# A change to a kernel

A Trainium2 kernel in raw Bass. Each change is traced through the code before it is run; then its result is given, and at the end why.

## The inputs

The reference program's inputs, by name, type and shape:

~~~text
x: float32 [16, 100, 256]
ctx_1024: float32 [16, 361, 256]
L0_xattn_Wq: float32 [256, 256]
L0_xattn_bq: float32 [256]
L0_xattn_Wk: float32 [256, 256]
L0_xattn_bk: float32 [256]
L0_xattn_Wv: float32 [256, 256]
L0_xattn_bv: float32 [256]
L0_xattn_Wo: float32 [256, 256]
L0_xattn_bo: float32 [256]
L0_ffn_gate_w: float32 [32, 256]
L0_ffn_gate_bias: float32 [32]
L0_ffn_w_gate: float32 [32, 128, 256]
L0_ffn_w_up: float32 [32, 128, 256]
L0_ffn_w_down: float32 [32, 256, 128]
L0_ffn_sh_gate: float32 [256, 256]
L0_ffn_sh_up: float32 [256, 256]
L0_ffn_sh_down: float32 [256, 256]
~~~

## The kernel

This version passes the check below. Parts that the changes do not touch are left out, as marked.

~~~python
from contextlib import ExitStack
import concourse.bass as bass
from concourse import mybir
ALU = mybir.AluOpType
ACT = mybir.ActivationFunctionType
AX = mybir.AxisListType
F32 = mybir.dt.float32
F32R = mybir.dt.float32r
BF16 = mybir.dt.bfloat16
P = 128
D = 256
KC = D // P
NB = 16
S = 100
NG = 4
BG = NB // NG
TG = BG * S
T = NB * S
NH = 16
DH = D // NH
HC = NH // KC
QUADS = NH // 4
VW = DH + 2
VX = VW + DH
KQ_DMAS = HC + 1
NE = 32
NX = NE + 2
FI = 128
NGRP = 8
EPG = NE // NGRP
TOPG = 4
EPS = 1e-5
ROUTE_SCALE = 2.5
HALVES = 2
CPH = 2
STEPS = NX * CPH
CST = P + TG + BG
MASKED = -1e30
TAKEN = -3e38
NOWHERE = -2e38
WEIGHT_ORDER = (1, 2, 0, 3)
RING = (4, 5, 5, 4)
def block_kernel(nc, x, ctx_t, w_attn, w_gate_t, col_bias, row_bias, gate_bias, w_exp, consts, out_t):
    comb = nc.dram_tensor("combine_rows", (NX, T), F32).ap()
    with ExitStack() as top:
        sem = lambda name: top.enter_context(nc.semaphore(name))
        keep = lambda name, shape, dt=F32: top.enter_context(nc.sbuf_tensor(name, shape, dt))
        ps = top.enter_context(nc.psum_tensor("ps", [P, 8, 512], F32))
        proj_part = ExitStack()
        tmp = lambda name, shape, dt=F32: proj_part.enter_context(nc.sbuf_tensor(name, shape, dt))
# ... lines 51 to 60 left out
        rstd = tmp("rstd", [S, BG])
        proj_part.close()
        x1t_all = keep("x1t_all", [P, KC, T])
        h_hi_all = keep("h_hi_all", [P, KC, T], F32R)
        h_lo_all = keep("h_lo_all", [P, KC, T], F32R)
        w_raw = keep("w_raw", [P, 2, 3 * D])
        cst = keep("cst", [P, CST])
        gb = keep("gb", [S, NE])
        part = ExitStack()
        tmp = lambda name, shape, dt=F32: part.enter_context(nc.sbuf_tensor(name, shape, dt))
# ... lines 71 to 76 left out
        wa_hi = tmp("wa_hi", [P, 4, KC, D], F32R)
        wa_lo = tmp("wa_lo", [P, 4, KC, D], F32R)
        wg = tmp("wg", [P, KC, NE])
        wg_hi = tmp("wg_hi", [P, KC, NE], F32R)
        wg_lo = tmp("wg_lo", [P, KC, NE], F32R)
        cb_qk = tmp("cb_qk", [P, 2, KC])
        rb_vo = tmp("rb_vo", [S, 2, D])
        half_rows = tmp("half_rows", [2 * NG, TG])
# ... lines 85 to 90 left out
        loop = lambda name, shape, dt=F32: pass_part.enter_context(nc.sbuf_tensor(name, shape, dt))
# ... lines 92 to 119 left out
        wsum = tmp("wsum", [S, 2, NB])
        comb_t = tmp("comb_t", [NE, T])
        part.close()
        w_hi = keep("w_hi", [P, 2, 3 * D], F32R)
        w_lo = keep("w_lo", [P, 2, 3 * D], F32R)
        cw = keep("cw", [P, 2, CPH * TG])
        act = keep("act", [P, 4, TG])
        a_hi = keep("a_hi", [P, 4, TG], F32R)
        a_lo = keep("a_lo", [P, 4, TG], F32R)
        y_out = keep("y_out", [P, 4, TG])
        zero_b = keep("zero_b", [P, TG], BF16)
        const_in = sem("const_in"); weight_in = [sem(f"weight_in{i}") for i in range(4)]; gate_in = sem("gate_in"); bias_in = sem("bias_in")
# ... lines 132 to 148 left out
        proj_psum = sem("proj_psum"); x1_ready = sem("x1_ready")
        st2_done = sem("st2_done"); mv2_done = sem("mv2_done"); var2_ready = sem("var2_ready")
        rstd2_ready = sem("rstd2_ready"); h1_ready = sem("h1_ready")
        ht_psum = sem("ht_psum"); h_hi_ready = sem("h_hi_ready"); h_lo_ready = sem("h_lo_ready"); x1t_ready = sem("x1t_ready")
        lt_psum = sem("lt_psum"); lt_ready = sem("lt_ready"); logit_psum = sem("logit_psum"); tanh_ready = sem("tanh_ready")
        step = sem("routing_step"); cmb_ready = sem("cmb_ready")
        cmbt_psum = sem("cmbt_psum"); cmbt_ready = sem("cmbt_ready"); cmb_out = sem("cmb_out")
        wr_in = [sem(f"wr_in{i}") for i in range(2)]; wd_in = [sem(f"wd_in{i}") for i in range(2)]; cw_in = [sem(f"cw_in{i}") for i in range(2)]
        gu_hi = sem("gu_hi"); gu_lo = sem("gu_lo"); dn_hi = sem("dn_hi"); dn_lo = sem("dn_lo")
        gu_psum = sem("gu_psum"); tanh_e = sem("tanh_e"); opened = sem("opened"); gated = sem("gated"); weighted = sem("weighted")
        a_hi_ready = sem("a_hi_ready"); a_lo_ready = sem("a_lo_ready"); down_done = sem("down_done")
        zero_ready = sem("zero_ready"); y_ready = sem("y_ready"); y_stored = sem("y_stored")
        block = top.enter_context(nc.Block())
        f = lambda ap: ap.bitcast(F32)
        def wait_alone(eng, semaphore, value, met, met_value):
            value = value if isinstance(value, int) else eng.snap(eng.to_reg(value))
            eng.wait_ge(met, met_value)
            eng.wait_ge(semaphore, value)
        def each_batch(eng, work):
            work(0, 0, 0)
            with eng.Fori(0, NG - 1) as g:
                for i in range(1, 5):
                    work(4 * g + i, i % 4, g + i // 4)
            for B in range(NB - 3, NB):
                work(B, B % 4, B // 4)
        last_batch = lambda B: isinstance(B, int) and B == NB - 1
        batch_cols = lambda B: bass.ds(B * S, S)
# ... lines 176 to 179 left out
        def _(sp):
            def rows_load(g):
                sp.dma_start(x_g[:], x[:, bass.ds(g * BG, BG), :]).then_inc(x_in, 16)
            def context_load(g):
                sp.dma_start(ctx_f[:], ctx_t[:, :, bass.ds(g * TG, TG)]).then_inc(ctx_in, 16)
# ... lines 185 to 226 left out
            def gate_up_load(e, slot):
                sp.dma_start(w_raw[:, slot, 0:2 * D],
                             w_exp[bass.ds(e, 1), :, 0:2 * D].rearrange("o p n -> p (o n)")).then_inc(wr_in[slot], 16)
            def down_load(e, slot):
                sp.dma_start(w_raw[:, slot, 2 * D:],
                             w_exp[bass.ds(e, 1), :, 2 * D:].rearrange("o p n -> p (o n)")).then_inc(wd_in[slot], 16)
            def combine_loads(h, e, slot):
                row = comb[bass.ds(e, 1), h * CPH * TG:(h + 1) * CPH * TG]
                sp.dma_start(cw[:, slot, :], row.to_broadcast([P, CPH * TG])).then_inc(cw_in[slot], 16)
            for slot in range(2):
                gate_up_load(slot, slot)
# ... lines 238 to 241 left out
            sp.wait_ge(cmbt_ready, 2)
            sp.dma_start(comb[NX - NE:NX, :], comb_t[:]).then_inc(cmb_out, 16)
            sp.wait_ge(cmb_out, 16)
            def pair_loads(h, e):
                for slot in range(2):
                    E = h * NX + e + slot
                    wait_alone(sp, gu_lo, E - 1, half_ready, 1)
                    gate_up_load(e + slot, slot)
                    wait_alone(sp, dn_lo, E - 1, half_ready, 1)
                    down_load(e + slot, slot)
                    wait_alone(sp, weighted, CPH * (E - 1), half_ready, 1)
                    combine_loads(h, e + slot, slot)
            def output_stores(h):
                for c in range(CPH):
                    for m in range(KC):
                        sp.wait_ge(y_ready, (h * CPH + c) * KC + m + 1)
                        sp.dma_start(out_t[m * P:(m + 1) * P, (h * CPH + c) * TG:(h * CPH + c + 1) * TG],
                                     y_out[:, c * KC + m, :]).then_inc(y_stored, 16)
# ... lines 260 to 265 left out
            output_stores(1)
            sp.wait_ge(y_stored, 16 * HALVES * 4)
        @block.gpsimd
        def _(pool):
            for s in range(2):
                pool.memset(f(k_blocks[:, s]), 0.0).then_inc(blocks_zeroed, 1)
            pool.memset(half_rows[:], 0.5).then_inc(half_ready, 1)
            pool.memset(pad_f[:, :, :, 0:1], 1.0).then_inc(v_pad, 1)
            pool.memset(pad_f[:, :, :, 1:2], 0.0).then_inc(v_pad, 1)
            pool.wait_ge(v_pad, 2)
            pool.tensor_copy(v_s[:, :, :, DH:VW], pad_f[:]).then_inc(v_pad, 1)
            pool.wait_ge(const_in, 16)
            with pool.Fori(0, NG) as g:
                pool.wait_ge(var_ready, g + 1)
                pool.tensor_tensor(rstd[:], ve[:], minus_half, ALU.pow).then_inc(rstd_ready, 1)
                pool.wait_ge(ctx_hi_ready, g + 1)
                pool.tensor_tensor(ctx_lo[:], ctx_f[:], f(ctx_hi[:]), ALU.subtract).then_inc(ctx_lo_ready, 1)
            def v_low(B, s):
                pool.wait_ge(v_hi_ready, B + 1)
                pool.tensor_tensor(v_s[:, s, :, VW:VX], v_all[:, bass.ds(B, 1), :].rearrange("p o (h d) -> p (o h) d", d=DH),
                                   f(v_s[:, s, :, 0:DH]), ALU.subtract).then_inc(v_lo_ready, 1)
            def second_rstd(B):
                pool.wait_ge(var2_ready, B + 1)
                pool.tensor_tensor(rstd2[:], ve2[:], minus_half[:, 0:1], ALU.pow).then_inc(rstd2_ready, 1)
            def batch(B, j, turns):
                pool.wait_ge(xr_in[j], 16 * (turns + 1))
                pool.tensor_tensor(x_r[:, j, :], x_r[:, j, :], rb_vo[:, 1, :], ALU.add).then_inc(xr_ready, 1)
                if not (isinstance(B, int) and B == 0):
                    second_rstd(B - 1)
                if not last_batch(B):
                    v_low(B + 1, (j + 1) % 2)
            pool.wait_ge(bias_in, 48)
            v_low(0, 0)
            each_batch(pool, batch)
            second_rstd(NB - 1)
            attention_over(pool)
            pool.memset(zero_b[:], 0.0).then_inc(zero_ready, 1)
            def weigh(N, s, E, new_expert):
                if new_expert:
                    pool.wait_ge(cw_in[(s // 2) % 2], 16 * E)
                pool.wait_ge(gated, N + 1)
                pool.tensor_tensor(act[:, s, :], act[:, s, :], cw[:, (s // 2) % 2, (s % 2) * TG:(s % 2 + 1) * TG],
                                   ALU.mult).then_inc(weighted, 1)
            with pool.Fori(0, HALVES * STEPS // 4) as p:
                for s in range(4):
                    weigh(4 * p + s, s, p + 1, s % 2 == 0)
        @block.scalar
        def _(a):
            def context(g):
                a.wait_ge(ctx_in, 16 * (g + 1))
                a.activation(ctx_hi[:], ctx_f[:], ACT.Copy).then_inc(ctx_hi_ready, 1)
            def projections(g):
                cols = bass.ds(g * TG, TG)
                a.wait_ge(xt_psum, g + 1)
                a.activation(xt_hi[:], ps[:, 2:2 + KC, 0:TG], ACT.Copy).then_inc(xt_hi_ready, 1)
                for m in range(KC):
                    a.wait_ge(k_psum, KC * g + m + 1)
# ... lines 323 to 332 left out
            for i in WEIGHT_ORDER:
                a.wait_ge(weight_in[i], 16)
                a.activation(wa_hi[:, i, :, :], wa[:, i, :, :], ACT.Copy).then_inc(w_hi_ready, 1)
            a.wait_ge(gate_in, 16)
            a.activation(wg_hi[:], wg[:], ACT.Copy).then_inc(w_hi_ready, 1)
            a.wait_ge(const_in, 16)
            a.activation(ident_b[:], cst[0:S, 0:S], ACT.Copy).then_inc(const_cast, 1)
            a.activation(mask_b[:], mask_f[0:S, :], ACT.Copy).then_inc(const_cast, 1)
            a.wait_ge(bias_in, 48)
            with a.Fori(0, NG - 1) as g:
                projections(g)
            projections(NG - 1)
            def v_high(B, s):
                a.activation(v_s[:, s, :, 0:DH], v_all[:, bass.ds(B, 1), :].rearrange("p o (h d) -> p (o h) d", d=DH),
                             ACT.Copy).then_inc(v_hi_ready, 1)
            def exps(B, j, quad):
                a.wait_ge(nm_ready, 2 * B + quad // 2 + 1)
# ... lines 350 to 352 left out
            def high_part(B, b):
                a.wait_ge(pt_psum, QUADS * B + b + 1)
                a.activation(pt_hi[:, b % 2, :], ps[0:S, RING[b], 0:TG], ACT.Copy).then_inc(pt_hi_ready, 1)
            def o_high(B):
                a.wait_ge(ot_psum, B + 1)
                a.activation(ot_hi[:], ps[:, 7, 8 * VX:8 * VX + KC * S].rearrange("p (k q) -> p k q", k=KC),
                             ACT.Copy).then_inc(ot_hi_ready, 1)
            def norm_out(B):
                a.wait_ge(ht_psum, B + 1)
                a.activation(h_hi_all[:, :, batch_cols(B)], ps[:, 5, 0:KC * S].rearrange("p (k q) -> p k q", k=KC),
                             ACT.Copy).then_inc(h_hi_ready, 1)
                a.activation(x1t_all[:, :, batch_cols(B)], ps[:, 5, KC * S:2 * KC * S].rearrange("p (k q) -> p k q", k=KC),
                             ACT.Copy).then_inc(x1t_ready, 1)
            def batch(B, j, turns):
                first = isinstance(B, int) and B == 0
                more = not last_batch(B)
                high_part(B, 0)
                if not first:
                    o_high(B - 1)
                high_part(B, 1)
                if not first:
                    exps(B, j, 3)
                if more:
                    exps(B + 1, j + 1, 0)
                high_part(B, 2)
                high_part(B, 3)
                if more:
                    v_high(B + 1, (j + 1) % 2)
                    exps(B + 1, j + 1, 1)
                    exps(B + 1, j + 1, 2)
                if not first:
                    norm_out(B - 1)
# ... lines 385 to 391 left out
            for c in range(NG):
                a.wait_ge(lt_psum, c + 1)
                a.activation(logit_t[:, c * TG:(c + 1) * TG], ps[0:NE, c, 0:TG], ACT.Copy).then_inc(lt_ready, 1)
            a.wait_ge(logit_psum, 1)
            a.activation(rt[:, 0, :], ps[0:S, 4, :], ACT.Tanh, scale=0.5).then_inc(tanh_ready, 1)
            def split_gu(loaded, slot):
                a.wait_ge(wr_in[slot], 16 * loaded)
                a.activation(w_hi[:, slot, 0:2 * D], w_raw[:, slot, 0:2 * D], ACT.Copy).then_inc(gu_hi, 1)
            def split_dn(loaded, slot):
                a.wait_ge(wd_in[slot], 16 * loaded)
                a.activation(w_hi[:, slot, 2 * D:], w_raw[:, slot, 2 * D:], ACT.Copy).then_inc(dn_hi, 1)
            def lead(N, s, pair):
                a.wait_ge(gu_psum, N + 1)
                a.activation(act[:, s, :], ps[:, 4 + 2 * (s % 2), 0:TG], ACT.Tanh, scale=0.5).then_inc(tanh_e, 1)
            def split(N, s, pair):
                if s % 2 == 1:
                    split_dn(pair + 1, s // 2)
                elif not (isinstance(N, int) and N // 2 + 1 >= HALVES * NX):
                    split_gu(pair + 1 + s // 2, (s // 2 + 1) % 2)
            def lag(N, s):
                a.wait_ge(weighted, N + 1)
                a.activation(a_hi[:, s, :], act[:, s, :], ACT.Copy).then_inc(a_hi_ready, 1)
            a.wait_ge(half_out, 16)
            split_gu(1, 0)
            lead(0, 0, 0)
            split(0, 0, 0)
            for i in range(2):
                a.wait_ge(cmbt_psum, i + 1)
                a.activation(comb_t[:, 2 * i * TG:2 * (i + 1) * TG].rearrange("p (c t) -> p c t", c=2),
                             ps[0:NE, 2 * i:2 * i + 2, 0:TG], ACT.Copy).then_inc(cmbt_ready, 1)
            total = HALVES * STEPS
            with a.Fori(0, total // 4 - 1) as p:
                for s in range(4):
                    k = 4 * p + s
                    lead(k + 1, (s + 1) % 4, p + (s + 1) // 4)
                    lag(k, s)
                    split(k + 1, (s + 1) % 4, p + (s + 1) // 4)
            for k in range(total - 4, total):
                if k + 1 < total:
                    lead(k + 1, (k + 1) % 4, (k + 1) // 4)
                lag(k, k % 4)
                if k + 1 < total:
                    split(k + 1, (k + 1) % 4, (k + 1) // 4)
        @block.vector
        def _(v):
            def group_stats(g):
                wait_alone(v, x_in, 16 * (g + 1), const_in, 16)
                for j in range(BG):
                    v.bn_stats(st[:, j, :], x_g[:, j, :]).then_inc(st_done, 1)
                wait_alone(v, st_done, BG * (g + 1), const_in, 16)
                for j in range(BG):
                    v.bn_aggr(mv[:, j, :], st[:, j, :]).then_inc(mv_done, 1)
                v.wait_ge(mv_done, BG * (g + 1))
                v.tensor_scalar(ve[:], mv[:, :, 1], EPS, None, ALU.add).then_inc(var_ready, 1)
            def normalise_group(g):
                v.wait_ge(rstd_ready, g + 1)
                for j in range(BG):
                    v.tensor_scalar(xn[:, j, :], x_g[:, j, :], mv[:, j, 0:1], rstd[:, j:j + 1],
                                    ALU.subtract, ALU.mult).then_inc(xn_ready, 1)
            def projections(g):
                cols = bass.ds(g * TG, TG)
                more = not (isinstance(g, int) and g == NG - 1)
                v.wait_ge(xt_hi_ready, g + 1)
                v.tensor_tensor(xt_lo[:], ps[:, 2:2 + KC, 0:TG], f(xt_hi[:]), ALU.subtract).then_inc(xt_lo_ready, 1)
                if more:
                    group_stats(g + 1)
                for m in range(KC):
                    v.wait_ge(k_hi_ready, KC * g + m + 1)
                    v.scalar_tensor_tensor(k_lo_all[:, m, cols], ps[:, m, 0:TG], cb_qk[:, 1, m:m + 1],
                                           f(k_hi_all[:, m, cols]), ALU.add, ALU.subtract).then_inc(k_lo_ready, 1)
                if more:
                    normalise_group(g + 1)
                for i in range(2):
                    v.wait_ge(v_psum, 2 * g + i + 1)
                    v.tensor_tensor(v_all[:, bass.ds(g * BG + 2 * i, 2), :],
                                    ps[0:S, 4 + i, :].rearrange("p (b d) -> p b d", b=2),
                                    rb_vo[:, 0, :].unsqueeze(1).to_broadcast([S, 2, D]), ALU.add).then_inc(v_ready, 1)
                for m in range(KC):
                    v.wait_ge(q_hi_ready, KC * g + m + 1)
                    v.scalar_tensor_tensor(q_lo_all[:, m, cols], ps[:, 6 + m, 0:TG], cb_qk[:, 0, m:m + 1],
                                           f(q_hi_all[:, m, cols]), ALU.add, ALU.subtract).then_inc(q_lo_ready, 1)
            v.sem_inc(k_lo_ready, KC)
            v.sem_inc(v_ready, 2)
            group_stats(0)
            normalise_group(0)
            for i, matrix in enumerate(WEIGHT_ORDER):
                v.wait_ge(w_hi_ready, i + 1)
                v.tensor_tensor(wa_lo[:, matrix, :, :], wa[:, matrix, :, :], f(wa_hi[:, matrix, :, :]),
                                ALU.subtract).then_inc(w_lo_ready, 1)
            v.wait_ge(w_hi_ready, 5)
            v.tensor_tensor(wg_lo[:], wg[:], f(wg_hi[:]), ALU.subtract).then_inc(w_lo_ready, 1)
            v.wait_ge(bias_in, 48)
            with v.Fori(0, NG - 1) as g:
                projections(g)
            projections(NG - 1)
            def maximum(B, i):
                v.wait_ge(score_psum, 2 * B + i + 1)
                v.tensor_reduce(nm[:, 8 * i:8 * i + 8].rearrange("p (r n) -> p r n", r=2),
                                ps[0:S, 2 * i:2 * i + 2, 0:TG].rearrange("p r (n k) -> p r n k", k=S), AX.X, ALU.max,
                                negate=True).then_inc(max_ready, 1)
                v.wait_ge(max_ready, 2 * B + i + 1)
                v.tensor_scalar(nm_scaled[:, 8 * i:8 * i + 8], nm[:, 8 * i:8 * i + 8], DH ** -0.5, None,
                                ALU.mult).then_inc(nm_ready, 1)
            def low_part(B, b):
                v.wait_ge(pt_hi_ready, QUADS * B + b + 1)
                v.tensor_tensor(pt_lo[:, b % 2, :], ps[0:S, RING[b], 0:TG], f(pt_hi[:, b % 2, :]),
                                ALU.subtract).then_inc(pt_lo_ready, 1)
            def residual(B, j):
                v.wait_ge(xr_ready, B + 1)
                v.wait_ge(proj_psum, B + 1)
                v.tensor_tensor(x1[:, j % 2, :], ps[0:S, 4, 0:D], x_r[:, j, :], ALU.add).then_inc(x1_ready, 1)
            def norm_stats(B, j):
                wait_alone(v, x1_ready, B + 1, const_in, 16)
                v.bn_stats(st2[:], x1[:, j % 2, :]).then_inc(st2_done, 1)
                wait_alone(v, st2_done, B + 1, const_in, 16)
                v.bn_aggr(mv2[:], st2[:]).then_inc(mv2_done, 1)
                v.wait_ge(mv2_done, B + 1)
                v.tensor_scalar(ve2[:], mv2[:, 1:2], EPS, None, ALU.add).then_inc(var2_ready, 1)
            def normalise(B, j):
                v.wait_ge(rstd2_ready, B + 1)
                v.tensor_scalar(h1[:, j % 2, :], x1[:, j % 2, :], mv2[:, 0:1], rstd2[:], ALU.subtract,
                                ALU.mult).then_inc(h1_ready, 1)
# ... lines 514 to 524 left out
            def o_low(B):
                v.wait_ge(ot_hi_ready, B + 1)
                v.tensor_tensor(ot_lo[:], ps[:, 7, 8 * VX:8 * VX + KC * S].rearrange("p (k q) -> p k q", k=KC), f(ot_hi[:]),
                                ALU.subtract).then_inc(ot_lo_ready, 1)
            def norm_low(B):
                v.wait_ge(x1t_ready, B + 1)
                v.tensor_tensor(h_lo_all[:, :, batch_cols(B)], ps[:, 5, 0:KC * S].rearrange("p (k q) -> p k q", k=KC),
                                f(h_hi_all[:, :, batch_cols(B)]), ALU.subtract).then_inc(h_lo_ready, 1)
            def batch(B, j, turns):
                first = isinstance(B, int) and B == 0
                more = not last_batch(B)
                low_part(B, 0)
                if not first:
                    o_low(B - 1)
                low_part(B, 1)
                if more:
                    maximum(B + 1, 0)
                if not first:
                    residual(B - 1, (j - 1) % 4)
                    norm_stats(B - 1, (j - 1) % 4)
                low_part(B, 2)
                low_part(B, 3)
                if not first:
                    normalise(B - 1, (j - 1) % 4)
                if more:
                    maximum(B + 1, 1)
                rows_out(B)
                if not first:
                    norm_low(B - 1)
            v.sem_inc(h_lo_ready, 1)
            maximum(0, 0)
            maximum(0, 1)
            each_batch(v, batch)
            o_low(NB - 1)
            residual(NB - 1, (NB - 1) % 4)
            norm_stats(NB - 1, (NB - 1) % 4)
            normalise(NB - 1, (NB - 1) % 4)
            norm_low(NB - 1)
            done = [0]
            def then(*instructions):
                for i in instructions:
                    i.then_inc(step, 1)
                done[0] += len(instructions)
                v.wait_ge(step, done[0])
            def split_gu(count, slot):
                v.wait_ge(gu_hi, count)
                v.tensor_tensor(w_lo[:, slot, 0:2 * D], w_raw[:, slot, 0:2 * D], f(w_hi[:, slot, 0:2 * D]),
                                ALU.subtract).then_inc(gu_lo, 1)
            def route():
                R = lambda i: rt[:, i, :]
                by_group = lambda ap: ap.rearrange("p (n e) -> p n e", e=EPG)
# ... lines 576 to 584 left out
                     v.tensor_tensor(gs[:, 2, :], pair_min[:, :, 0], pair_min[:, :, 1], ALU.max))
                then(v.tensor_tensor(gs[:, 1, :], gs[:, 1, :], gs[:, 2, :], ALU.max))
                then(v.tensor_tensor(gs[:, 0, :], gs[:, 0, :], gs[:, 1, :], ALU.add))
                split_gu(1, 0)
                of_batch = lambda i, b: gs[:, i, b * NGRP:(b + 1) * NGRP]
                then(*[v.max(best[:, b, :], of_batch(0, b)) for b in range(NB)])
                then(v.tensor_scalar(best[:, :, TOPG:], best[:, :, TOPG:], NOWHERE, None, ALU.min))
# ... lines 592 to 604 left out
            route()
            def lead(N, s):
                v.wait_ge(tanh_e, N + 1)
                v.scalar_tensor_tensor(act[:, s, :], act[:, s, :], 1.0, ps[:, 4 + 2 * (s % 2), 0:TG], ALU.add,
                                       ALU.mult).then_inc(opened, 1)
                v.wait_ge(opened, N + 1)
                v.tensor_tensor(act[:, s, :], act[:, s, :], ps[:, 5 + 2 * (s % 2), 0:TG], ALU.mult).then_inc(gated, 1)
            def split_at(pair, s, last=False):
                if s % 2 == 1:
                    slot = s // 2
                    v.wait_ge(dn_hi, 2 * pair + slot + 1)
                    v.tensor_tensor(w_lo[:, slot, 2 * D:], w_raw[:, slot, 2 * D:], f(w_hi[:, slot, 2 * D:]),
                                    ALU.subtract).then_inc(dn_lo, 1)
                elif not last:
                    split_gu(2 * pair + s // 2 + 2, (s // 2 + 1) % 2)
            def lag(N, s):
                v.wait_ge(a_hi_ready, N + 1)
                v.tensor_tensor(a_lo[:, s, :], act[:, s, :], f(a_hi[:, s, :]), ALU.subtract).then_inc(a_lo_ready, 1)
            def outputs(h):
                for c in range(CPH):
                    v.wait_ge(down_done, STEPS * (h + 1) - CPH + c + 1)
                    for m in range(KC):
                        if h:
                            v.wait_ge(y_stored, 16 * (c * KC + m + 1))
                        v.tensor_tensor(y_out[:, c * KC + m, :], ps[:, c * KC + m, 0:TG],
                                        x1t_all[:, m, (h * CPH + c) * TG:(h * CPH + c + 1) * TG],
                                        ALU.add).then_inc(y_ready, 1)
            lead(0, 0)
            split_at(0, 0)
            total = HALVES * STEPS
            for h in range(HALVES):
                with v.Fori(h * STEPS // 4, (h + 1) * STEPS // 4 - (1 if h else 0)) as p:
                    for s in range(4):
                        k = 4 * p + s
                        lead(k + 1, (s + 1) % 4)
                        lag(k, s)
                        split_at(p + (s + 1) // 4, (s + 1) % 4)
                if h == 0:
                    outputs(0)
            for k in range(total - 4, total):
                if k + 1 < total:
                    lead(k + 1, (k + 1) % 4)
                lag(k, k % 4)
                if k + 1 < total:
                    split_at((k + 1) // 4, (k + 1) % 4, last=(k + 1) // 2 + 1 >= HALVES * NX)
            outputs(1)
        @block.tensor
        def _(t):
            def product(out, pairs):
                n = 3 * len(pairs)
                i = 0
                for w_h, w_l, m_h, m_l in pairs:
                    for w, m in ((w_h, m_h), (w_h, m_l), (w_l, m_h)):
                        last = t.matmul(out, w, m, start=(i == 0), stop=(i == n - 1))
                        i += 1
                return last
            t.wait_ge(const_in, 16)
            with t.Fori(0, NG) as g:
                t.wait_ge(xn_ready, BG * (g + 1))
                for k in range(KC):
                    for j in range(BG):
                        last = t.transpose(ps[:, 2 + k, j * S:(j + 1) * S], xn[:, j, k * P:(k + 1) * P], ident[0:S, 0:S])
                last.then_inc(xt_psum, 1)
                t.wait_ge(w_lo_ready, 1)
                t.wait_ge(k_lo_ready, KC * (g + 1))
                t.wait_ge(ctx_hi_ready, g + 1)
                t.wait_ge(ctx_lo_ready, g + 1)
                for m in range(KC):
                    w = lambda a, k: a[:, 1, k, m * P:(m + 1) * P]
                    product(ps[:, m, 0:TG], [(w(wa_hi, k), w(wa_lo, k), ctx_hi[:, k, :], ctx_lo[:, k, :])
                                             for k in range(KC)]).then_inc(k_psum, 1)
                t.wait_ge(w_lo_ready, 2)
                t.wait_ge(v_ready, 2 * (g + 1))
                for j in range(BG):
# ... lines 679 to 699 left out
            def half_scores(B, j, turns, i):
                if i == 0:
                    t.wait_ge(kq_in[j % 2], KQ_DMAS * 16 * (2 * turns + j // 2 + 1))
                for b in (2 * i, 2 * i + 1):
                    last = scores(B, j, b)
                last.then_inc(score_psum, 1)
            def turn(B, j, b):
                for n in range(4):
                    last = t.transpose(ps[0:S, RING[b], n * S:(n + 1) * S],
                                       prob[:, j % 2, (4 * b + n) * S:(4 * b + n + 1) * S], ident[0:S, 0:S])
                last.then_inc(pt_psum, 1)
# ... lines 711 to 724 left out
            def turn_output(B):
                t.wait_ge(on_ready, B + 1)
                for k in range(KC):
                    last = t.transpose(ps[:, 7, 8 * VX + k * S:8 * VX + (k + 1) * S], on[:, k * P:(k + 1) * P], ident[0:S, 0:S])
                last.then_inc(ot_psum, 1)
            def project(B):
                t.wait_ge(ot_hi_ready, B + 1)
                t.wait_ge(ot_lo_ready, B + 1)
                product(ps[0:S, 4, 0:D], [(ot_hi[:, k, :], ot_lo[:, k, :], wa_hi[:, 3, k, :], wa_lo[:, 3, k, :])
                                          for k in range(KC)]).then_inc(proj_psum, 1)
            def turn_rows(B, j):
                t.wait_ge(h1_ready, B + 1)
                for i, rows in enumerate((h1, x1)):
                    for k in range(KC):
                        last = t.transpose(ps[:, 5, (KC * i + k) * S:(KC * i + k + 1) * S],
                                           rows[:, j % 2, k * P:(k + 1) * P], ident[0:S, 0:S])
                last.then_inc(ht_psum, 1)
            def batch(B, j, turns):
                first = isinstance(B, int) and B == 0
                more = not last_batch(B)
                ahead = (B + 1, (j + 1) % 4, turns + (j + 1) // 4)
                t.wait_ge(prob_ready, NH * B + 4)
                turn(B, j, 0)
                t.wait_ge(prob_ready, NH * B + 8)
                if more:
                    half_scores(*ahead, 0)
                if not first:
                    turn_output(B - 1)
                    t.wait_ge(h_lo_ready, B)
                turn(B, j, 1)
                values(B, j, 0)
                if not first:
                    project(B - 1)
                values(B, j, 1)
                t.wait_ge(prob_ready, NH * B + 12)
                turn(B, j, 2)
                t.wait_ge(prob_ready, NH * (B + 1))
                if not first:
                    t.wait_ge(x1_ready, B)
                turn(B, j, 3)
                if more:
                    half_scores(*ahead, 1)
                values(B, j, 2)
                values(B, j, 3).then_inc(pv_psum, 1)
                if not first:
                    turn_rows(B - 1, (j - 1) % 4)
            t.wait_ge(const_cast, 2)
            t.wait_ge(w_lo_ready, 5)
            t.wait_ge(k_lo_ready, KC * (NG + 1))
            t.wait_ge(v_pad, 3)
            half_scores(0, 0, 0, 0)
            half_scores(0, 0, 0, 1)
            each_batch(t, batch)
            def logits(c):
                t.wait_ge(h_lo_ready, BG * (c + 1) + 1)
                cols = slice(c * TG, (c + 1) * TG)
                product(ps[0:NE, c, 0:TG], [(wg_hi[:, k, :], wg_lo[:, k, :], h_hi_all[:, k, cols], h_lo_all[:, k, cols])
                                            for k in range(KC)]).then_inc(lt_psum, 1)
            logits(0)
            turn_output(NB - 1)
            logits(1)
            project(NB - 1)
            logits(2)
            t.wait_ge(h_lo_ready, NB)
            turn_rows(NB - 1, (NB - 1) % 4)
            for b in range(NB):
                if b == NB - BG:
                    logits(NG - 1)
                t.wait_ge(lt_ready, b // BG + 1)
                last = t.transpose(ps[0:S, 4, b * NE:(b + 1) * NE], logit_t[:, b * S:(b + 1) * S], ident[0:NE, 0:NE])
            last.then_inc(logit_psum, 1)
            def gate_up(N, s, col, experts):
                slot = s // 2
                if s % 2 == 0:
                    t.wait_ge(gu_hi, experts)
                    t.wait_ge(gu_lo, experts)
                if not (isinstance(N, int) and N < 2):
                    t.wait_ge(gated, N - 1)
                for part_of in range(2):
                    w = lambda a, k: a[:, slot, (2 * part_of + k) * P:(2 * part_of + k + 1) * P]
                    last = product(ps[:, 4 + 2 * (s % 2) + part_of, 0:TG],
                                   [(w(w_hi, k), w(w_lo, k), h_hi_all[:, k, col:col + TG], h_lo_all[:, k, col:col + TG])
                                    for k in range(KC)])
                last.then_inc(gu_psum, 1)
            def down(k, s, experts):
                slot = s // 2
                if s % 2 == 0:
                    t.wait_ge(dn_hi, experts)
                    t.wait_ge(dn_lo, experts)
                t.wait_ge(a_hi_ready, k + 1)
                t.wait_ge(a_lo_ready, k + 1)
                for m in range(KC):
                    w = lambda a: a[:, slot, 2 * D + m * P:2 * D + (m + 1) * P]
                    for i, (ww, mm) in enumerate(((w_hi, a_hi), (w_hi, a_lo), (w_lo, a_hi))):
                        last = t.matmul(ps[:, (s % 2) * KC + m, 0:TG], w(ww), mm[:, s, :], start=False, stop=False,
                                        skip_group_check=True)
                last.then_inc(down_done, 1)
            t.wait_ge(tanh_ready, 1)
            gate_up(0, 0, 0, 1)
            gate_up(1, 1, TG, 1)
            t.wait_ge(cmb_ready, 1)
            for b in range(NB):
                last = t.transpose(ps[0:NE, b // BG, (b % BG) * S:(b % BG + 1) * S], rt[:, 7, b * NE:(b + 1) * NE],
                                   ident[0:S, 0:S])
                if b % 8 == 7:
                    last.then_inc(cmbt_psum, 1)
            t.wait_ge(cmbt_ready, 2)
            total = HALVES * STEPS
            for h in range(HALVES):
# ... lines 834 to 838 left out
                col = lambda c, later: ((h + later) * CPH + c) * TG
                with t.Fori(h * STEPS // 4, (h + 1) * STEPS // 4 - 1) as p:
                    for s in range(4):
                        gate_up(4 * p + s + 2, (s + 2) % 4, col(s % 2, 0), 2 * p + s // 2 + 2)
                        down(4 * p + s, s, 2 * p + s // 2 + 1)
                for s in range(4):
                    N = (h + 1) * STEPS - 4 + s
                    if N + 2 < total:
                        gate_up(N + 2, (s + 2) % 4, col(s % 2, 1 if s >= 2 else 0), N // 2 + 2)
                    down(N, s, N // 2 + 1)
def constants():
    import numpy as np
    cst = np.zeros((P, CST), np.float32)
    cst[:, 0:P] = np.eye(P)
    causal = np.where(np.arange(S)[None, :] <= np.arange(S)[:, None], 0.0, MASKED)
    cst[0:S, P:P + TG] = np.tile(causal, (1, 4))
    cst[:, -BG:] = -0.5
    return cst
def kernel(x, ctx_1024, L0_xattn_Wq, L0_xattn_bq, L0_xattn_Wk, L0_xattn_bk, L0_xattn_Wv, L0_xattn_bv, L0_xattn_Wo,
# ... lines 858 to 862 left out
    A = np.asarray
# ... lines 864 to 867 left out
    down = np.concatenate([A(L0_ffn_sh_down).T.reshape(2, FI, D), turned(L0_ffn_w_down)])
# ... lines 869 to 882 left out
    args = [nc.dram_tensor(k, a.shape, mybir.dt.from_np(a.dtype), kind="ExternalInput").ap() for k, a in arrays.items()]
    out_t = nc.dram_tensor("out_t", (D, T), F32, kind="ExternalOutput").ap()
# ... lines 885 to 888 left out
~~~

## The check

Each version is built for the chip and then run in the instruction-level simulator with its race detector on. The run must end, and the outputs must be finite and agree with the reference within bounds. A version can fail by a data race, a semaphore race, a deadlock, NaN or inf, wrong values, a read of memory that it has not written, or a refusal by the build. The simulator fills memory that was never written with NaN and refuses most reads of bytes that still belong to an earlier tile. The race detector takes semaphore waits and drains, with what follows from them, as order. Queue order serves between TensorE's matmuls and transposes, except in the row-tile case below; on another engine it does not order a compute instruction's write after an earlier compute instruction's read, whatever the distance. It also counts as data races, when nothing orders them, two engines on one PSUM bank and 32-partition quadrant, reads included; two matmuls from different row tiles of one tiling mode into one bank and quadrant; and two Pool instructions in which different Q7 cores both read or both write the same 16 partitions, the cores being counted from each operand's start partition. A wait on an engine's compute instruction covers its earlier compute instructions. Most reads of SBUF or PSUM bytes last written under another tensor's name are refused, padding included.

## Change 1, to the kernel above

~~~diff
--- before.py
+++ after.py
@@ -61,8 +61,7 @@
         rstd = tmp("rstd", [S, BG])
         proj_part.close()
         x1t_all = keep("x1t_all", [P, KC, T])
-        h_hi_all = keep("h_hi_all", [P, KC, T], F32R)
-        h_lo_all = keep("h_lo_all", [P, KC, T], F32R)
+        h_all = keep("h_all", [P, KC, T])
         w_raw = keep("w_raw", [P, 2, 3 * D])
         cst = keep("cst", [P, CST])
         gb = keep("gb", [S, NE])
@@ -77,8 +76,6 @@
         wa_hi = tmp("wa_hi", [P, 4, KC, D], F32R)
         wa_lo = tmp("wa_lo", [P, 4, KC, D], F32R)
         wg = tmp("wg", [P, KC, NE])
-        wg_hi = tmp("wg_hi", [P, KC, NE], F32R)
-        wg_lo = tmp("wg_lo", [P, KC, NE], F32R)
         cb_qk = tmp("cb_qk", [P, 2, KC])
         rb_vo = tmp("rb_vo", [S, 2, D])
         half_rows = tmp("half_rows", [2 * NG, TG])
@@ -120,12 +117,8 @@
         wsum = tmp("wsum", [S, 2, NB])
         comb_t = tmp("comb_t", [NE, T])
         part.close()
-        w_hi = keep("w_hi", [P, 2, 3 * D], F32R)
-        w_lo = keep("w_lo", [P, 2, 3 * D], F32R)
         cw = keep("cw", [P, 2, CPH * TG])
         act = keep("act", [P, 4, TG])
-        a_hi = keep("a_hi", [P, 4, TG], F32R)
-        a_lo = keep("a_lo", [P, 4, TG], F32R)
         y_out = keep("y_out", [P, 4, TG])
         zero_b = keep("zero_b", [P, TG], BF16)
         const_in = sem("const_in"); weight_in = [sem(f"weight_in{i}") for i in range(4)]; gate_in = sem("gate_in"); bias_in = sem("bias_in")
@@ -149,14 +142,13 @@
         proj_psum = sem("proj_psum"); x1_ready = sem("x1_ready")
         st2_done = sem("st2_done"); mv2_done = sem("mv2_done"); var2_ready = sem("var2_ready")
         rstd2_ready = sem("rstd2_ready"); h1_ready = sem("h1_ready")
-        ht_psum = sem("ht_psum"); h_hi_ready = sem("h_hi_ready"); h_lo_ready = sem("h_lo_ready"); x1t_ready = sem("x1t_ready")
+        ht_psum = sem("ht_psum"); h_ready = sem("h_ready"); x1t_ready = sem("x1t_ready")
         lt_psum = sem("lt_psum"); lt_ready = sem("lt_ready"); logit_psum = sem("logit_psum"); tanh_ready = sem("tanh_ready")
         step = sem("routing_step"); cmb_ready = sem("cmb_ready")
         cmbt_psum = sem("cmbt_psum"); cmbt_ready = sem("cmbt_ready"); cmb_out = sem("cmb_out")
         wr_in = [sem(f"wr_in{i}") for i in range(2)]; wd_in = [sem(f"wd_in{i}") for i in range(2)]; cw_in = [sem(f"cw_in{i}") for i in range(2)]
-        gu_hi = sem("gu_hi"); gu_lo = sem("gu_lo"); dn_hi = sem("dn_hi"); dn_lo = sem("dn_lo")
         gu_psum = sem("gu_psum"); tanh_e = sem("tanh_e"); opened = sem("opened"); gated = sem("gated"); weighted = sem("weighted")
-        a_hi_ready = sem("a_hi_ready"); a_lo_ready = sem("a_lo_ready"); down_done = sem("down_done")
+        down_done = sem("down_done")
         zero_ready = sem("zero_ready"); y_ready = sem("y_ready"); y_stored = sem("y_stored")
         block = top.enter_context(nc.Block())
         f = lambda ap: ap.bitcast(F32)
@@ -245,9 +237,9 @@
             def pair_loads(h, e):
                 for slot in range(2):
                     E = h * NX + e + slot
-                    wait_alone(sp, gu_lo, E - 1, half_ready, 1)
+                    wait_alone(sp, gu_psum, CPH * (E - 1), half_ready, 1)
                     gate_up_load(e + slot, slot)
-                    wait_alone(sp, dn_lo, E - 1, half_ready, 1)
+                    wait_alone(sp, down_done, CPH * (E - 1), half_ready, 1)
                     down_load(e + slot, slot)
                     wait_alone(sp, weighted, CPH * (E - 1), half_ready, 1)
                     combine_loads(h, e + slot, slot)
@@ -333,8 +325,6 @@
             for i in WEIGHT_ORDER:
                 a.wait_ge(weight_in[i], 16)
                 a.activation(wa_hi[:, i, :, :], wa[:, i, :, :], ACT.Copy).then_inc(w_hi_ready, 1)
-            a.wait_ge(gate_in, 16)
-            a.activation(wg_hi[:], wg[:], ACT.Copy).then_inc(w_hi_ready, 1)
             a.wait_ge(const_in, 16)
             a.activation(ident_b[:], cst[0:S, 0:S], ACT.Copy).then_inc(const_cast, 1)
             a.activation(mask_b[:], mask_f[0:S, :], ACT.Copy).then_inc(const_cast, 1)
@@ -359,8 +349,8 @@
                              ACT.Copy).then_inc(ot_hi_ready, 1)
             def norm_out(B):
                 a.wait_ge(ht_psum, B + 1)
-                a.activation(h_hi_all[:, :, batch_cols(B)], ps[:, 5, 0:KC * S].rearrange("p (k q) -> p k q", k=KC),
-                             ACT.Copy).then_inc(h_hi_ready, 1)
+                a.activation(h_all[:, :, batch_cols(B)], ps[:, 5, 0:KC * S].rearrange("p (k q) -> p k q", k=KC),
+                             ACT.Copy).then_inc(h_ready, 1)
                 a.activation(x1t_all[:, :, batch_cols(B)], ps[:, 5, KC * S:2 * KC * S].rearrange("p (k q) -> p k q", k=KC),
                              ACT.Copy).then_inc(x1t_ready, 1)
             def batch(B, j, turns):
@@ -394,44 +384,28 @@
                 a.activation(logit_t[:, c * TG:(c + 1) * TG], ps[0:NE, c, 0:TG], ACT.Copy).then_inc(lt_ready, 1)
             a.wait_ge(logit_psum, 1)
             a.activation(rt[:, 0, :], ps[0:S, 4, :], ACT.Tanh, scale=0.5).then_inc(tanh_ready, 1)
-            def split_gu(loaded, slot):
-                a.wait_ge(wr_in[slot], 16 * loaded)
-                a.activation(w_hi[:, slot, 0:2 * D], w_raw[:, slot, 0:2 * D], ACT.Copy).then_inc(gu_hi, 1)
-            def split_dn(loaded, slot):
-                a.wait_ge(wd_in[slot], 16 * loaded)
-                a.activation(w_hi[:, slot, 2 * D:], w_raw[:, slot, 2 * D:], ACT.Copy).then_inc(dn_hi, 1)
             def lead(N, s, pair):
                 a.wait_ge(gu_psum, N + 1)
                 a.activation(act[:, s, :], ps[:, 4 + 2 * (s % 2), 0:TG], ACT.Tanh, scale=0.5).then_inc(tanh_e, 1)
-            def split(N, s, pair):
-                if s % 2 == 1:
-                    split_dn(pair + 1, s // 2)
-                elif not (isinstance(N, int) and N // 2 + 1 >= HALVES * NX):
-                    split_gu(pair + 1 + s // 2, (s // 2 + 1) % 2)
-            def lag(N, s):
-                a.wait_ge(weighted, N + 1)
-                a.activation(a_hi[:, s, :], act[:, s, :], ACT.Copy).then_inc(a_hi_ready, 1)
+            def a_turn(N, s):
+                if not (isinstance(N, int) and N < 4):
+                    a.wait_ge(down_done, N - 3)
+                lead(N, s, 0)
             a.wait_ge(half_out, 16)
-            split_gu(1, 0)
             lead(0, 0, 0)
-            split(0, 0, 0)
             for i in range(2):
                 a.wait_ge(cmbt_psum, i + 1)
                 a.activation(comb_t[:, 2 * i * TG:2 * (i + 1) * TG].rearrange("p (c t) -> p c t", c=2),
                              ps[0:NE, 2 * i:2 * i + 2, 0:TG], ACT.Copy).then_inc(cmbt_ready, 1)
             total = HALVES * STEPS
-            with a.Fori(0, total // 4 - 1) as p:
+            for k in range(4):
+                a_turn(k + 1, (k + 1) % 4)
+            with a.Fori(1, total // 4 - 1) as p:
                 for s in range(4):
                     k = 4 * p + s
-                    lead(k + 1, (s + 1) % 4, p + (s + 1) // 4)
-                    lag(k, s)
-                    split(k + 1, (s + 1) % 4, p + (s + 1) // 4)
-            for k in range(total - 4, total):
-                if k + 1 < total:
-                    lead(k + 1, (k + 1) % 4, (k + 1) // 4)
-                lag(k, k % 4)
-                if k + 1 < total:
-                    split(k + 1, (k + 1) % 4, (k + 1) // 4)
+                    a_turn(k + 1, (s + 1) % 4)
+            for k in range(total - 4, total - 1):
+                a_turn(k + 1, (k + 1) % 4)
         @block.vector
         def _(v):
             def group_stats(g):
@@ -478,8 +452,6 @@
                 v.wait_ge(w_hi_ready, i + 1)
                 v.tensor_tensor(wa_lo[:, matrix, :, :], wa[:, matrix, :, :], f(wa_hi[:, matrix, :, :]),
                                 ALU.subtract).then_inc(w_lo_ready, 1)
-            v.wait_ge(w_hi_ready, 5)
-            v.tensor_tensor(wg_lo[:], wg[:], f(wg_hi[:]), ALU.subtract).then_inc(w_lo_ready, 1)
             v.wait_ge(bias_in, 48)
             with v.Fori(0, NG - 1) as g:
                 projections(g)
@@ -526,10 +498,6 @@
                 v.wait_ge(ot_hi_ready, B + 1)
                 v.tensor_tensor(ot_lo[:], ps[:, 7, 8 * VX:8 * VX + KC * S].rearrange("p (k q) -> p k q", k=KC), f(ot_hi[:]),
                                 ALU.subtract).then_inc(ot_lo_ready, 1)
-            def norm_low(B):
-                v.wait_ge(x1t_ready, B + 1)
-                v.tensor_tensor(h_lo_all[:, :, batch_cols(B)], ps[:, 5, 0:KC * S].rearrange("p (k q) -> p k q", k=KC),
-                                f(h_hi_all[:, :, batch_cols(B)]), ALU.subtract).then_inc(h_lo_ready, 1)
             def batch(B, j, turns):
                 first = isinstance(B, int) and B == 0
                 more = not last_batch(B)
@@ -549,9 +517,7 @@
                 if more:
                     maximum(B + 1, 1)
                 rows_out(B)
-                if not first:
-                    norm_low(B - 1)
-            v.sem_inc(h_lo_ready, 1)
+            v.sem_inc(x1t_ready, 1)
             maximum(0, 0)
             maximum(0, 1)
             each_batch(v, batch)
@@ -559,17 +525,12 @@
             residual(NB - 1, (NB - 1) % 4)
             norm_stats(NB - 1, (NB - 1) % 4)
             normalise(NB - 1, (NB - 1) % 4)
-            norm_low(NB - 1)
             done = [0]
             def then(*instructions):
                 for i in instructions:
                     i.then_inc(step, 1)
                 done[0] += len(instructions)
                 v.wait_ge(step, done[0])
-            def split_gu(count, slot):
-                v.wait_ge(gu_hi, count)
-                v.tensor_tensor(w_lo[:, slot, 0:2 * D], w_raw[:, slot, 0:2 * D], f(w_hi[:, slot, 0:2 * D]),
-                                ALU.subtract).then_inc(gu_lo, 1)
             def route():
                 R = lambda i: rt[:, i, :]
                 by_group = lambda ap: ap.rearrange("p (n e) -> p n e", e=EPG)
@@ -585,7 +546,6 @@
                      v.tensor_tensor(gs[:, 2, :], pair_min[:, :, 0], pair_min[:, :, 1], ALU.max))
                 then(v.tensor_tensor(gs[:, 1, :], gs[:, 1, :], gs[:, 2, :], ALU.max))
                 then(v.tensor_tensor(gs[:, 0, :], gs[:, 0, :], gs[:, 1, :], ALU.add))
-                split_gu(1, 0)
                 of_batch = lambda i, b: gs[:, i, b * NGRP:(b + 1) * NGRP]
                 then(*[v.max(best[:, b, :], of_batch(0, b)) for b in range(NB)])
                 then(v.tensor_scalar(best[:, :, TOPG:], best[:, :, TOPG:], NOWHERE, None, ALU.min))
@@ -609,17 +569,6 @@
                                        ALU.mult).then_inc(opened, 1)
                 v.wait_ge(opened, N + 1)
                 v.tensor_tensor(act[:, s, :], act[:, s, :], ps[:, 5 + 2 * (s % 2), 0:TG], ALU.mult).then_inc(gated, 1)
-            def split_at(pair, s, last=False):
-                if s % 2 == 1:
-                    slot = s // 2
-                    v.wait_ge(dn_hi, 2 * pair + slot + 1)
-                    v.tensor_tensor(w_lo[:, slot, 2 * D:], w_raw[:, slot, 2 * D:], f(w_hi[:, slot, 2 * D:]),
-                                    ALU.subtract).then_inc(dn_lo, 1)
-                elif not last:
-                    split_gu(2 * pair + s // 2 + 2, (s // 2 + 1) % 2)
-            def lag(N, s):
-                v.wait_ge(a_hi_ready, N + 1)
-                v.tensor_tensor(a_lo[:, s, :], act[:, s, :], f(a_hi[:, s, :]), ALU.subtract).then_inc(a_lo_ready, 1)
             def outputs(h):
                 for c in range(CPH):
                     v.wait_ge(down_done, STEPS * (h + 1) - CPH + c + 1)
@@ -630,23 +579,17 @@
                                         x1t_all[:, m, (h * CPH + c) * TG:(h * CPH + c + 1) * TG],
                                         ALU.add).then_inc(y_ready, 1)
             lead(0, 0)
-            split_at(0, 0)
             total = HALVES * STEPS
             for h in range(HALVES):
                 with v.Fori(h * STEPS // 4, (h + 1) * STEPS // 4 - (1 if h else 0)) as p:
                     for s in range(4):
                         k = 4 * p + s
                         lead(k + 1, (s + 1) % 4)
-                        lag(k, s)
-                        split_at(p + (s + 1) // 4, (s + 1) % 4)
                 if h == 0:
                     outputs(0)
             for k in range(total - 4, total):
                 if k + 1 < total:
                     lead(k + 1, (k + 1) % 4)
-                lag(k, k % 4)
-                if k + 1 < total:
-                    split_at((k + 1) // 4, (k + 1) % 4, last=(k + 1) // 2 + 1 >= HALVES * NX)
             outputs(1)
         @block.tensor
         def _(t):
@@ -750,7 +693,7 @@
                     half_scores(*ahead, 0)
                 if not first:
                     turn_output(B - 1)
-                    t.wait_ge(h_lo_ready, B)
+                    t.wait_ge(x1t_ready, B)
                 turn(B, j, 1)
                 values(B, j, 0)
                 if not first:
@@ -769,23 +712,25 @@
                 if not first:
                     turn_rows(B - 1, (j - 1) % 4)
             t.wait_ge(const_cast, 2)
-            t.wait_ge(w_lo_ready, 5)
+            t.wait_ge(w_lo_ready, 4)
+            t.wait_ge(gate_in, 16)
             t.wait_ge(k_lo_ready, KC * (NG + 1))
             t.wait_ge(v_pad, 3)
             half_scores(0, 0, 0, 0)
             half_scores(0, 0, 0, 1)
             each_batch(t, batch)
             def logits(c):
-                t.wait_ge(h_lo_ready, BG * (c + 1) + 1)
+                t.wait_ge(x1t_ready, BG * (c + 1) + 1)
                 cols = slice(c * TG, (c + 1) * TG)
-                product(ps[0:NE, c, 0:TG], [(wg_hi[:, k, :], wg_lo[:, k, :], h_hi_all[:, k, cols], h_lo_all[:, k, cols])
-                                            for k in range(KC)]).then_inc(lt_psum, 1)
+                for k in range(KC):
+                    last = t.matmul(ps[0:NE, c, 0:TG], wg[:, k, :], h_all[:, k, cols], start=k == 0, stop=k == KC - 1)
+                last.then_inc(lt_psum, 1)
             logits(0)
             turn_output(NB - 1)
             logits(1)
             project(NB - 1)
             logits(2)
-            t.wait_ge(h_lo_ready, NB)
+            t.wait_ge(x1t_ready, NB)
             turn_rows(NB - 1, (NB - 1) % 4)
             for b in range(NB):
                 if b == NB - BG:
@@ -793,31 +738,26 @@
                 t.wait_ge(lt_ready, b // BG + 1)
                 last = t.transpose(ps[0:S, 4, b * NE:(b + 1) * NE], logit_t[:, b * S:(b + 1) * S], ident[0:NE, 0:NE])
             last.then_inc(logit_psum, 1)
-            def gate_up(N, s, col, experts):
+            def gate_up(N, s, col, loaded):
                 slot = s // 2
                 if s % 2 == 0:
-                    t.wait_ge(gu_hi, experts)
-                    t.wait_ge(gu_lo, experts)
+                    t.wait_ge(wr_in[slot], 16 * loaded)
                 if not (isinstance(N, int) and N < 2):
                     t.wait_ge(gated, N - 1)
                 for part_of in range(2):
-                    w = lambda a, k: a[:, slot, (2 * part_of + k) * P:(2 * part_of + k + 1) * P]
-                    last = product(ps[:, 4 + 2 * (s % 2) + part_of, 0:TG],
-                                   [(w(w_hi, k), w(w_lo, k), h_hi_all[:, k, col:col + TG], h_lo_all[:, k, col:col + TG])
-                                    for k in range(KC)])
+                    for k in range(KC):
+                        at = (2 * part_of + k) * P
+                        last = t.matmul(ps[:, 4 + 2 * (s % 2) + part_of, 0:TG], w_raw[:, slot, at:at + P], h_all[:, k, col:col + TG],
+                                        start=k == 0, stop=k == KC - 1)
                 last.then_inc(gu_psum, 1)
-            def down(k, s, experts):
+            def down(k, s, loaded):
                 slot = s // 2
                 if s % 2 == 0:
-                    t.wait_ge(dn_hi, experts)
-                    t.wait_ge(dn_lo, experts)
-                t.wait_ge(a_hi_ready, k + 1)
-                t.wait_ge(a_lo_ready, k + 1)
+                    t.wait_ge(wd_in[slot], 16 * loaded)
+                t.wait_ge(weighted, k + 1)
                 for m in range(KC):
-                    w = lambda a: a[:, slot, 2 * D + m * P:2 * D + (m + 1) * P]
-                    for i, (ww, mm) in enumerate(((w_hi, a_hi), (w_hi, a_lo), (w_lo, a_hi))):
-                        last = t.matmul(ps[:, (s % 2) * KC + m, 0:TG], w(ww), mm[:, s, :], start=False, stop=False,
-                                        skip_group_check=True)
+                    last = t.matmul(ps[:, (s % 2) * KC + m, 0:TG], w_raw[:, slot, 2 * D + m * P:2 * D + (m + 1) * P], act[:, s, :],
+                                    start=False, stop=False, skip_group_check=True)
                 last.then_inc(down_done, 1)
             t.wait_ge(tanh_ready, 1)
             gate_up(0, 0, 0, 1)
@@ -839,13 +779,13 @@
                 col = lambda c, later: ((h + later) * CPH + c) * TG
                 with t.Fori(h * STEPS // 4, (h + 1) * STEPS // 4 - 1) as p:
                     for s in range(4):
-                        gate_up(4 * p + s + 2, (s + 2) % 4, col(s % 2, 0), 2 * p + s // 2 + 2)
-                        down(4 * p + s, s, 2 * p + s // 2 + 1)
+                        gate_up(4 * p + s + 2, (s + 2) % 4, col(s % 2, 0), p + s // 2 + 1)
+                        down(4 * p + s, s, p + 1)
                 for s in range(4):
                     N = (h + 1) * STEPS - 4 + s
                     if N + 2 < total:
-                        gate_up(N + 2, (s + 2) % 4, col(s % 2, 1 if s >= 2 else 0), N // 2 + 2)
-                    down(N, s, N // 2 + 1)
+                        gate_up(N + 2, (s + 2) % 4, col(s % 2, 1 if s >= 2 else 0), (N + 2) // 4 + 1)
+                    down(N, s, N // 4 + 1)
 def constants():
     import numpy as np
     cst = np.zeros((P, CST), np.float32)
~~~

### Trace

1. Hunks in order.
 - `h_all` (fp32) replaces `h_hi_all` and `h_lo_all`, so everything allocated after it moves down 12800 bytes per partition.
 - `wg_hi`, `wg_lo`, `w_hi`, `w_lo`, `a_hi`, `a_lo` and their semaphores go, so `cw`, `act`, `y_out`, `zero_b` move within the memory of `part`.
 - SP: w_raw reloads wait on `gu_psum` and `down_done`.
 - Scalar: gate cast and splits go, `norm_out` writes `h_all`, `a_turn` waits on `down_done`.
 - Vector: `norm_low`, `split_*`, `lag` go, and `v.sem_inc(x1t_ready, 1)` replaces the `h_lo_ready` one.
 - Tensor: waits move to `x1t_ready`, `gate_in`, `wr_in`, `wd_in`, `weighted`; products become single fp32 matmuls in banks 0-7.

2. Does the shift make w_raw overlap projection buffers? The used projection names are x_g and xn (4096 each), ctx_f, ctx_hi, ctx_lo, xt_hi, xt_lo (3200 each), st, mv, ve and rstd: 24192 plus about 160 bytes. `x1t_all` plus `h_all` is 25600. If the ten omitted lines hold these names, w_raw still starts above them. The allocations themselves are left out. `h_all` keeps the start of `h_hi_all`, and the same Scalar instruction writes it.

3. Late buffers: cw takes 0..6400 of part's region, act 6400..12800, y_out 12800..19200, zero_b 19200..20000. Formerly w_hi and w_lo took 0..12288, then cw, act and the rest up to 45088. Does act[0] now hit something live in routing? `lead(0, 0, 0)` writes 6400..8000; the old `split_gu(1, 0)` wrote w_lo at 6144..8192 during routing, so no routing tensor lived there. The other act slots are written after `cmbt_psum` 2. The cw and zero_b writes depend partly on `attention_over` and omitted SP lines, which are not shown; nothing printed gives a conflict.

4. x1t_ready counts: one from Vector's `sem_inc`, then one per `norm_out`. Can two increments meet Tensor's wait for 1 at B=1? `norm_out(0)` needs `ht_psum` 1, which comes from `turn_rows(0)` at the end of Tensor batch 1, after that wait. Only `sem_inc` can meet it, and it is ordered before Scalar's first increment. At B=2 the wait for 2 means norm_out(0); at B=15 the wait for 15 means norm_out(13). `logits` waits for 5, 9, 13, 17; `turn_rows(15)` waits for 16, which is norm_out(14). Each covers the bank 5 reads and the h_all columns. A hidden waiter on x1t_ready would see the extra one, but none is printed.

5. Waits lost with `norm_low`. Vector no longer waits for x1t_ready at each batch end. residual(B) overwrites x1[:, B%2], last read by turn_rows(B-2) and normalise(B-2). It waits `proj_psum` B+1; project(B) is in Tensor batch B+1, behind turn_rows(B-2), which waited `h1_ready` B-1. Both reads are covered, and so is h1.

6. Is bn_aggr(B) writing mv2 ordered after normalise(B-1) reading it? normalise(B-1) gives h1_ready B, turn_rows(B-1) waits for it in Tensor batch B, project(B) follows, and residual(B) waits for that. Ordered. `st2` has mv2_done, `ve2` has rstd2_ready. nm and nm_scaled are ordered by nm_ready, Scalar's exps and pt_hi_ready, pt_lo and ot_lo by the Tensor transposes before the next hi copy.

7. Tensor formerly learned of Vector's progress through h_lo_ready. Banks read by rows_out(B-1) are covered by `on_ready` B in turn_output(B-1), before values(B). Scores banks are covered by prob_ready through nm_ready. x1t_all in `outputs` is covered by down_done, since Tensor waited x1t_ready 17 before any gate_up.

8. Expert loads. Expert E uses slot E%2 and load number E//2+1. In the loop `gate_up(4 * p + s + 2, ..., p + s // 2 + 1)`: p=0, s=0 is N=2, expert 1, slot 1, load 1; s=2 is N=4, expert 2, slot 0, load 2. At p=17, s=2, N=72 is expert 36, load 19, and 17+1+1=19. Tail N=66: next is 68, expert 34, load 18, as (N+2)//4+1. The last, N+2=135: 34. down uses p+1: k=4p..4p+3 are experts 2p and 2p+1, load p+1. Correct.

9. Reload safety: expert E overwrites expert E-2, whose last gate_up is N=2E-3, giving gu_psum 2E-2 = CPH*(E-1). down_done is the same count. E=2 waits for 2 and E=35 for 68. The next DMA on a semaphore is issued only after Tensor passed its wait on the previous one, so increments do not mix.

10. Deadlock? SP holds expert E's down load for down(2E-3), which has gate_up(2E-1) before it; that needs expert E-1 only, already loaded. At the half boundary E=35 needs down(67), behind gate_up(68) and gate_up(69), which need expert 34; its waits are 66. Vector does lead(68), then outputs(0) on down_done 67 and 68; Scalar lead(68) needs down_done 65, gu_psum 69. No cycle appears in the printed lines; later_loads is left out.

11. act ring: a_turn(N) waits N-3, met by down(N-4), last reader of that slot. N=4 waits 1; loop p=1..32 gives N=5..132; tail 133..135. down waited `weighted`, which follows gated, opened and tanh_e, so Vector's and Pool's accesses are covered too. Vector's lead waits tanh_e N+1 before touching the slot.

12. PSUM: gate_up(N) rewrites the bank pair of N-2 after gated N-1, with Scalar's read ahead of it through tanh_e. First use of bank 4 follows tanh_ready; bank 5 follows x1t_ready 17. cmb transposes into banks 0-3 follow lt_ready 4.

13. Operands: w_raw, h_all, wg and act are fp32 in SBUF on both sides, 128 contraction rows, 400 columns within one bank, outputs fp32. Down still accumulates with start=False; the seeding lines are left out and unchanged. wg comes by DMA, with `gate_in` 16 waited by Tensor. w_lo_ready now reaches 4, and the wait asks 4. Full fp32 is no less exact than the split.

14. Forecast: no fault follows from the printed lines. The riskiest new access is Scalar's tanh write into act[:, s] while Tensor may still be reading that slot; `a.wait_ge(down_done, N - 3)` closes it. The residual risk sits in the omitted allocations and waits, with the two-engine x1t_ready next. The version should pass.

Verdict before the run: it passes the check (chance of passing: 83 in 100).

### Result

The version passed the check. It also gave the right result on a Trainium2 chip.

## Why change 1 passed

A near version deadlocked:

~~~text
DeadlockException: Deadlock detected!
simulate(): machine quiescent with 16 timeline(s) still parked — deadlock:
  Core 0: PE waits for ACT, ACT waits for PE.
  The program has branches, so an instruction said to be still to come may never run.
  Core 0: PE is stuck at I-2332 (Matmult, kernel.py:651): x1t_ready (Sem165) is 0 and must be >= 1. ACT I-998 (Activation, kernel.py:355) would add 1, but comes 29 instructions after I-940, where ACT is stuck; 7 more instructions would add to it.
  Core 0: ACT is stuck at I-940 (Activation, kernel.py:346): pt_psum (Sem147) is 5 and must be >= 6. PE I-2309 (Matmult, kernel.py:651) adds 1 on each pass of its 
~~~

From that version to this one:

~~~diff
--- before.py
+++ after.py
@@ -63,5 +63,4 @@
         x1t_all = keep("x1t_all", [P, KC, T])
         h_all = keep("h_all", [P, KC, T])
-        spare = keep("spare", [P, KC, T])
         w_raw = keep("w_raw", [P, 2, 3 * D])
         cst = keep("cst", [P, CST])
@@ -519,4 +518,5 @@
                     maximum(B + 1, 1)
                 rows_out(B)
+            v.sem_inc(x1t_ready, 1)
             maximum(0, 0)
             maximum(0, 1)
@@ -721,5 +721,5 @@
             each_batch(t, batch)
             def logits(c):
-                t.wait_ge(x1t_ready, BG * (c + 1))
+                t.wait_ge(x1t_ready, BG * (c + 1) + 1)
                 cols = slice(c * TG, (c + 1) * TG)
                 for k in range(KC):
@@ -731,5 +731,5 @@
             project(NB - 1)
             logits(2)
-            t.wait_ge(x1t_ready, NB - 1)
+            t.wait_ge(x1t_ready, NB)
             turn_rows(NB - 1, (NB - 1) % 4)
             for b in range(NB):
~~~

The place that breaks most easily is the pipelined wait `t.wait_ge(x1t_ready, B)` in Tensor's `batch`. In batch 1 it asks for 1. Scalar's first increment comes from `norm_out(0)`, which waits for `ht_psum` 1, and Tensor gives that only in `turn_rows(0)` at the end of the same batch. The line `v.sem_inc(x1t_ready, 1)` supplies the first count, so batch B really waits for `norm_out(B - 2)`.

The near version lacks that line. Its message has PE at `x1t_ready` 0, needing 1, and ACT at `pt_psum` 5, needing 6. That is `high_part(1, 1)`: turn 0 of batch 1 gave the fifth increment, and the sixth is `turn(1, 1, 1)`, behind PE's wait. The message's I-998, 29 instructions further on, is likely the x1t copy in `norm_out`. The cycle follows from the code and is confirmed by the message.

The extra count also raises the later thresholds. `BG * (c + 1) + 1` gives 5, 9, 13 and 17, that is 4, 8, 12 and 16 finished batches, and `t.wait_ge(x1t_ready, NB)` means `norm_out(14)`. With the old thresholds beside the new increment, each wait would ask for one finished batch fewer (not run).

The chip run gave the right result too.

The trace in hindsight. The forecast was right. Step 4 decided it: it names the increment that meets the wait at B=1, and the recounts 5, 9, 13, 17 and 16 hold. Step 3's "so no routing tensor lived there" is a guess: the old `split_gu(1, 0)` sits partway through `route`, so it says nothing about tensors used only earlier, and `route` is partly left out. The pass shows no conflict there in the simulator's run. Steps 2, 3, 6, 7 and 10 lean partly on left-out lines (allocations, `attention_over`, `exps`, `values`, `rows_out`, `later_loads`). The pass settles for the checker that w_raw's new place, the reload waits and the half boundary hold, and that no hidden waiter on `x1t_ready` fails it.

To carry over. When a pipelined wait moves to another semaphore, check that its first-trip value is supplied before the instruction that the waiting engine itself must issue later, and that every absolute threshold counts any priming increment.
